# A change to a kernel

A Trainium2 kernel in Tile for eight cores. Each change is traced through the code before it is run; then its result is given, and at the end why.

## The inputs

From the reference program:

~~~python
kernel_name = 'mk_vit_tower_d1_tok_img1024_r4_e47d9e'
~~~

The reference program's inputs, by name, type and shape, before any split over the cores:

~~~text
x: bfloat16 [64, 3, 96, 96]
L0_tok_cls_token: bfloat16 [1, 1, 256]
L0_tok_cls_pos_embedding: bfloat16 [1, 1, 256]
L0_tok_ln1_g: bfloat16 [768]
L0_tok_ln1_b: bfloat16 [768]
L0_tok_W: bfloat16 [768, 256]
L0_tok_bias: bfloat16 [256]
L0_tok_ln2_g: bfloat16 [256]
L0_tok_ln2_b: bfloat16 [256]
L0_attn_Wqkv: bfloat16 [256, 768]
L0_attn_bqkv: bfloat16 [768]
L0_attn_Wout: bfloat16 [256, 256]
L0_attn_bout: bfloat16 [256]
L0_ffn_W1: bfloat16 [1024, 256]
L0_ffn_b1: bfloat16 [1024]
L0_ffn_W2: bfloat16 [256, 1024]
L0_ffn_b2: bfloat16 [256]
~~~

## The kernel

This version passes the check below. Parts that the changes do not touch are left out, as marked.

~~~python
from contextlib import ExitStack
import numpy as np
import ml_dtypes
import concourse.bass as bass
import concourse.tile as tile
from concourse import mybir
from concourse.libnrt import PhysicalAddress
from concourse.replica_groups import get_dma_mask_from_physical
ACT = mybir.ActivationFunctionType
ALU = mybir.AluOpType
AX = mybir.AxisListType
F32 = mybir.dt.float32
BF = mybir.dt.bfloat16
EPS = 1e-5
MAGIC = 12582912.0
B, NT, D, NH = 8, 37, 256, 16
TOK = B * NT
TILES = [(0, 111), (111, 111), (222, 74)]
PAD = 27
def input_shard_spec():
    return {"x": (("core_a", "core_b", "hbm"), None, None, None)}
def _tables():
# ... lines 23 to 27 left out
    pe = np.concatenate([np.sin(xv), np.cos(xv), np.sin(yv), np.cos(yv)], axis=1)
    pe37 = np.concatenate([np.zeros((1, 256)), pe], axis=0)
    inv = 1.0 / (f32(10000.0) ** (np.arange(0, 16, 2, dtype=f32) / f32(16)))
    fr = np.arange(37, dtype=f32)[:, None] * inv[None]
    emb = np.concatenate([fr, fr], axis=1)
# ... lines 33 to 38 left out
    nsel = -(p[:, None] == 1).astype(f32)
    cf = np.concatenate([cosT, sinT, hm, pe111, nsel], axis=1).astype(f32)
# ... lines 41 to 46 left out
    cb = np.concatenate([np.eye(128), rows, cosT, sinT], axis=1).astype(ml_dtypes.bfloat16)
    return cf, cb
def _phys_on_chip(arm, rank):
    want = arm.logical - arm.logical % 8 + rank
    base = arm.pa.phys - arm.pa.phys % 8
    for k in range(8):
        pa = PhysicalAddress.from_phys(base + k, arm.pa.node_id)
        if pa.to_logical() == want:
            return pa
    raise AssertionError
def kernel(tc, ins, outs):
    nc = tc.nc
    pe, ve, act, gp, sp = nc.tensor, nc.vector, nc.scalar, nc.gpsimd, nc.sync
    cf_np, cb_np = _tables()
    cf_d = nc.inline_tensor(cf_np, name="cf_table")
    cb_d = nc.inline_tensor(cb_np, name="cb_table")
    x, out = ins["x"], outs[0]
    A = lambda n: ins[n]
    out_rows = out[:, :, :].rearrange("b n d -> (b n) d")
    with (
        tc.sbuf_pool(name="sb", bufs=1) as sb,
        tc.psum_pool(name="pm", bufs=2) as pm,
        tc.psum_pool(name="pw", bufs=1) as pw,
        ExitStack() as phase,
    ):
        act.preload_act_table_set("natural_log_exp_and_others")
        def S(shape, dt, name):
            return sb.tile(shape, dt, name=name)
        def P(shape, dt=F32):
            return pm.tile(shape, dt, name="mm")
# ... lines 77 to 82 stand in the diff
        g1 = S([128, 2, 3], BF, "g1")
        bl1 = S([128, 2, 3], BF, "bl1")
        cb = S([128, cb_np.shape[1]], BF, "cb")
        cf = S([128, cf_np.shape[1]], F32, "cf")
        xv = x.rearrange("b c (t r) w -> c b t (r w)", r=8)
        onesb = S([128, 512], BF, "onesb")
        ve.memset(onesb[:], 1.0)
        sp.dma_start(out=Wt[:].rearrange("p t c d -> p t (c d)"), in_=A("L0_tok_W").rearrange("(t p c) d -> p t (c d)", p=128, c=3))
        act.dma_start(out=cb[:], in_=cb_d[:, :])
        sp.dma_start(out=X[:, 0, :], in_=xv[0])
        act.dma_start(out=X[:, 1, :], in_=xv[1])
# ... lines 94 to 121 stand in the diff
        cosH, sinH = cb[:, 350:387], cb[:, 387:424]
        cosT, sinT, hm = cf[:, 0:37], cf[:, 37:74], cf[:, 74:82]
        peT = cf[0:111, 82:338]
        nsel = cf[0:2, 338:339]
        ones1 = onesb[0:1, 0:128]
        ones2 = onesb[0:2, 0:111]
        onesc = onesb[:, 0:1]
        epsc = S([128, 1], F32, "epsc")
        ve.memset(epsc[:], EPS)
        XP = TOK + 37
        xT = S([128, 6, XP], BF, "xT")
        xsq = S([128, 6, XP], BF, "xsq")
        ve.memset(xT[:].rearrange("p k (b n) -> p k b n", n=NT)[:, :, :, 0:1], 0.0)
        for t_ in (xT, xsq):
            ve.memset(t_[:, :, TOK:], 0.0)
        aT = S([128, 2, TOK + PAD], BF, "aT")
        qT = S([128, 2, TOK + PAD], BF, "qT")
        kT = S([128, 2, TOK + PAD], BF, "kT")
        for t_ in (aT, qT, kT):
            ve.memset(t_[:, :, TOK:], 0.0)
        km = S([128, 2, 8, TOK + PAD], BF, "km")
# ... lines 143 to 207 stand in the diff
                for j in range(6):
                    pe.matmul(stp[:, k_, i : i + 1], lhsT=t_[:, j, 111 * i : 111 * i + 111], rhs=onesc, start=(j == 0), stop=(j == 5))
        sums = S([111, 3], F32, "sums")
        ve.tensor_copy(out=sums[:], in_=stp[:, 0, :])
        musq = S([111, 3], F32, "musq")
# ... lines 213 to 301 stand in the diff
            Wf = (W1, W2)[w][:].rearrange("p a b -> p (a b)")
            k_ = slice(1024 * half, 1024 * half + 1024)
            ta, tb = TA[w]
            ve.tensor_scalar(out=ta[:], in0=Wf[:, k_], scalar1=TH[w][:, 0:1], scalar2=None, op0=ALU.is_gt)
            ve.tensor_scalar(out=tb[:], in0=Wf[:, k_], scalar1=TH[w][:, 1:2], scalar2=None, op0=ALU.is_lt)
            ve.tensor_tensor(out=TB[w][:, k_], in0=ta[:], in1=tb[:], op=ALU.subtract)
        T1T = S([128, 2, 1024], BF, "T1T")
        T2T = S([128, 8, 256], BF, "T2T")
        t1v = TB[0][:].rearrange("p (a b) -> p a b", a=8)
        t2v = TB[1][:].rearrange("p (a b) -> p a b", a=2)
        def turn1(a0, c):
            ps = P([128, 4, 128], BF)
            for a_ in range(4):
                pe.transpose(ps[:, a_, :], t1v[:, a0 + a_, 128 * c : 128 * c + 128], ident)
            act.copy(T1T[:, c, 128 * a0 : 128 * a0 + 512], ps[:].rearrange("p a b -> p (a b)"))
        def turn2(a_, k0):
            ps = P([128, 4, 128], BF)
# ... lines 319 to 327 stand in the diff
        def qk_mm(which, c):
            col = 256 * which + 128 * c
            r_ = []
            for Wm in (Wqkv, Wrot):
                t_ = pE.tile([128, 512], F32, name="z")[:, 0:TOK]
                for kk in range(2):
                    pe.matmul(t_, lhsT=Wm[:, kk, col : col + 128], rhs=aT[:, kk, 0:TOK], start=(kk == 0), stop=(kk == 1))
                r_.append(t_)
            return r_
        qk = {(w, c): qk_mm(w, c) for w, c in ((1, 0), (1, 1), (0, 0))}
        for c in range(2):
            j = 2 + c
            pq, pr = qk[1, c]
            t1, t2 = S([128, TOK], BF, f"t1{j}"), S([128, TOK], BF, f"t2{j}")
            ve.scalar_tensor_tensor(out=v_(t1[:]), in0=v_(pq), scalar=bqc[:, j : j + 1], in1=cosB, op0=ALU.add, op1=ALU.mult)
            ve.scalar_tensor_tensor(out=v_(t2[:]), in0=v_(pr), scalar=brc[:, j : j + 1], in1=sinB, op0=ALU.add, op1=ALU.mult)
            ve.tensor_tensor(out=kT[:, c, 0:TOK], in0=t1[:], in1=t2[:], op=ALU.add)
        qk[0, 1] = qk_mm(0, 1)
        QB = {}
        for c in range(2):
            for k, (src, bias) in enumerate(zip(qk[0, c], (bqc, brc))):
                QB[c, k] = S([128, TOK], BF, f"qb{c}{k}")
                act.activation(out=QB[c, k][:], in_=src, func=ACT.Identity, bias=bias[:, c : c + 1])
        for v in range(8):
            o_, i_, s_ = km[:, :, v, 0:TOK], kT[:, :, 0:TOK], hm[:, v : v + 1]
            if v in (1, 3, 5):
                act.activation(out=o_, in_=i_, func=ACT.Copy, scale=s_)
            elif v == 7:
                gp.tensor_scalar(out=o_, in0=i_, scalar1=s_, scalar2=1.0, op0=ALU.mult, op1=ALU.mult)
            else:
                ve.tensor_scalar(out=o_, in0=i_, scalar1=s_, scalar2=None, op0=ALU.mult)
        for c in range(2):
            t1, t2 = S([128, TOK], BF, f"t1{c}"), S([128, TOK], BF, f"t2{c}")
# ... lines 361 to 377 stand in the diff
        pA = phase.enter_context(tc.psum_pool(name="pA", bufs=1, reuse_waits="tile"))
        atT = S([128, 2, TOK], BF, "atT")
        NMT, AT, AN = {}, {}, {}
        def score(g):
            for c in range(2):
                Sp = pS.tile([128, 512], F32, name="Sp")
                for i in range(2):
                    b = 2 * g + i
                    pe.matmul(Sp[64 * i : 64 * i + 64, 0:296], lhsT=qT[:, c, NT * b : NT * b + 64], rhs=km[:, c, :, NT * b : NT * b + 37], start=True, stop=True)
                ve.tensor_reduce(out=NM[g][:, 8 * c : 8 * c + 8], in_=Sp[:, 0:296].rearrange("p (h n) -> p h n", n=NT), axis=AX.X, op=ALU.max, negate=True)
        def turn_max(g):
            ps = PW([128, 128], BF)
            pe.transpose(ps[:], NM[g][:], ident)
            NMT[g] = S([128, 128], BF, f"nmT{g}")
            act.copy(NMT[g][:], ps[:])
        def scoreT(g, i):
            b = 2 * g + i
            st = pT.tile([128, 8, NT], F32, name="st")
            for c in range(2):
                for v in range(8):
                    pe.matmul(st[64 * c : 64 * c + 64, v, :], lhsT=sel[:, 8 * c + v, :], rhs=NMT[g][:, 64 * i : 64 * i + 37], start=True, stop=False)
                    pe.matmul(st[64 * c : 64 * c + 37, v, :], lhsT=km[:, c, v, NT * b : NT * b + 37], rhs=qT[:, c, NT * b : NT * b + 37], start=False, stop=True)
            act.activation(out=PT[:, b, 0:296], in_=st[:].rearrange("p h n -> p (h n)"), func=ACT.Exp, scale=0.25)
        def pv(g):
            at = pA.tile([128, 8, 34], F32, name="at")
            for i in range(2):
                b = 2 * g + i
                for v in range(8):
                    pe.matmul(at[64 * i : 64 * i + 64, v, :], lhsT=PT[:, b, NT * v : NT * v + 64], rhs=Vb[:, b, v, :], start=True, stop=True)
            AT[g] = at
        def norm(g):
            atv = AT[g][:].rearrange("p v (c e) -> p c v e", e=17)
            rc = S([128, 2, 8], F32, f"rc{g}")
            ve.reciprocal(out=rc[:].unsqueeze(3), in_=atv[:, :, :, 16:17])
            an = S([128, 2, 8, 16], BF, f"an{g}")
            ve.tensor_tensor(out=an[:], in0=atv[:, :, :, 0:16], in1=rc[:].unsqueeze(3).to_broadcast([128, 2, 8, 16]), op=ALU.mult)
            AN[g] = an
        def turn_out(g):
            ps = PW([128, 2, 128], BF)
            for c in range(2):
                pe.transpose(ps[:, c, :], AN[g][:, c].rearrange("p v e -> p (v e)"), ident)
            act.copy(
# ... lines 420 to 553 stand in the diff
                root = _phys_on_chip(arm, 0)
                if r == 0:
                    cc.wait_entry_barrier(synchronizes=[])
                    total = sum(bin(get_dma_mask_from_physical(_phys_on_chip(arm, s).phys, root.phys)).count("1") for s in range(1, 8))
                    for i in range(3):
                        cc.wait_inc(cc.sems[i], total, acquire=[land[i][:]])
                else:
                    for i in range(3):
                        cc.remote_dma(
                            land[i][:, r - 1, :], O[i][:], remote_sem=cc.sems[i], pid=root.pnc, routing_id=root.rid,
                            dma_engine_mask=get_dma_mask_from_physical(arm.pa.phys, root.phys),
                        )
        for i, (t0, n) in enumerate(TILES):
            dst = out_rows[TOK:, :].rearrange("(r m) d -> m r d", m=TOK)[t0 : t0 + n]
            sp.dma_start(out=dst, in_=land[i][:])
~~~

## The check

Each version is built for the chip and then run in the instruction-level simulator with its race detector on. The run must end, and the outputs must be finite and agree with the reference within bounds. A version can fail by a data race, a semaphore race, a deadlock, NaN or inf, wrong values, a read of memory that it has not written, or a refusal by the build. The simulator fills memory that was never written with NaN and refuses most reads of bytes that still belong to an earlier tile. Tile gives a tile its slot at its first write; tiles of one tag take their slots in the order in which the code first writes them, while other ready work may be reordered; a deadlock over slots is found when the kernel is built.

## Change 1, to the kernel above

~~~diff
--- before.py
+++ after.py
@@ -77,6 +77,9 @@
         def PW(shape, dt=F32):
             return pw.tile(shape, dt, name="pw")
         pE = phase.enter_context(tc.psum_pool(name="pE", bufs=5))
+        ET = mybir.EngineType
+        man = ExitStack()
+        man.enter_context(tc.manual_schedule(engines={ET.PE, ET.DVE, ET.Activation, ET.Pool}))
         X = S([96, 3, 768], BF, "X")
         Xr = S([96, 3, 6, 128], BF, "Xr")
         Wt = S([128, 2, 3, 256], BF, "Wt")
@@ -94,28 +97,30 @@
         sp.dma_start(out=X[:, 2, :], in_=xv[2])
         gp.dma_start(out=g1[:], in_=A("L0_tok_ln1_g").rearrange("(t p c) -> p t c", p=128, c=3))
         gp.dma_start(out=bl1[:], in_=A("L0_tok_ln1_b").rearrange("(t p c) -> p t c", p=128, c=3))
-        vecs = {}
-        for n in ("L0_tok_bias", "L0_tok_ln2_g", "L0_attn_bout", "L0_ffn_b2"):
-            vecs[n] = S([1, 256], BF, "v" + n)
-            gp.dma_start(out=vecs[n][:], in_=A(n).rearrange("(o d) -> o d", o=1))
         v3 = S([3, 256], BF, "v3")
+        vecs = {n: S([1, 256], BF, "v" + n) for n in ("L0_tok_bias", "L0_tok_ln2_g", "L0_attn_bout", "L0_ffn_b2")}
+        bq6 = S([6, 128], BF, "bq6")
+        b1r = S([2, 1024], BF, "b1r")
+        Wqkv = S([128, 2, 768], BF, "Wqkv")
+        Wout = S([128, 2, 256], BF, "Wout")
+        W1 = S([128, 8, 256], BF, "W1")
+        W2 = S([128, 2, 1024], BF, "W2")
+        row = lambda n: A(n).rearrange("(o d) -> o d", o=1)
+        act.dma_start(out=vecs["L0_tok_bias"][:], in_=row("L0_tok_bias"))
+        sp.dma_start(out=vecs["L0_tok_ln2_g"][:], in_=row("L0_tok_ln2_g"))
         gp.dma_start(out=v3[0:1, :], in_=A("L0_tok_cls_token").rearrange("a o d -> (a o) d"))
         gp.dma_start(out=v3[1:2, :], in_=A("L0_tok_cls_pos_embedding").rearrange("a o d -> (a o) d"))
-        gp.dma_start(out=v3[2:3, :], in_=A("L0_tok_ln2_b").rearrange("(o d) -> o d", o=1))
-        bq6 = S([6, 128], BF, "bq6")
+        gp.dma_start(out=v3[2:3, :], in_=row("L0_tok_ln2_b"))
         gp.dma_start(out=bq6[:], in_=A("L0_attn_bqkv").rearrange("(o d) -> o d", d=128))
-        b1r = S([2, 1024], BF, "b1r")
+        act.dma_start(out=cf[:], in_=cf_d[:, :])
+        sp.dma_start(out=Wqkv[:], in_=A("L0_attn_Wqkv").rearrange("(c p) d -> p c d", p=128))
+        sp.dma_start(out=Wout[:], in_=A("L0_attn_Wout").rearrange("(c p) d -> p c d", p=128))
+        gp.dma_start(out=vecs["L0_attn_bout"][:], in_=row("L0_attn_bout"))
+        gp.dma_start(out=vecs["L0_ffn_b2"][:], in_=row("L0_ffn_b2"))
+        sp.dma_start(out=W1[:], in_=A("L0_ffn_W1").rearrange("(c p) d -> p c d", p=128))
+        sp.dma_start(out=W2[:], in_=A("L0_ffn_W2").rearrange("(c p) d -> p c d", p=128))
         for o_ in range(2):
-            act.dma_start(out=b1r[o_ : o_ + 1, :], in_=A("L0_ffn_b1").rearrange("(o d) -> o d", o=1))
-        act.dma_start(out=cf[:], in_=cf_d[:, :])
-        Wqkv = S([128, 2, 768], BF, "Wqkv")
-        sp.dma_start(out=Wqkv[:], in_=A("L0_attn_Wqkv").rearrange("(c p) d -> p c d", p=128))
-        Wout = S([128, 2, 256], BF, "Wout")
-        sp.dma_start(out=Wout[:], in_=A("L0_attn_Wout").rearrange("(c p) d -> p c d", p=128))
-        W1 = S([128, 8, 256], BF, "W1")
-        sp.dma_start(out=W1[:], in_=A("L0_ffn_W1").rearrange("(c p) d -> p c d", p=128))
-        W2 = S([128, 2, 1024], BF, "W2")
-        sp.dma_start(out=W2[:], in_=A("L0_ffn_W2").rearrange("(c p) d -> p c d", p=128))
+            sp.dma_start(out=b1r[o_ : o_ + 1, :], in_=row("L0_ffn_b1"))
         ident = cb[:, 0:128]
         sel3 = cb[0:3, 128:239]
         selp = cb[0:1, 239:350]
@@ -143,65 +148,66 @@
         ve.memset(km[:, :, :, TOK:], 0.0)
         onesF = S([128, 128], F32, "onesF")
         ve.memset(onesF[:], 1.0)
-        NM = []
-        for g in range(4):
-            nm = S([128, 128], BF, f"nm{g}")
+        NM = [S([128, 128], BF, f"nm{g}") for g in range(4)]
+        for nm in NM:
             ve.memset(nm[:], 0.0)
-            NM.append(nm)
+        F16 = mybir.dt.float16
+        m1536 = S([128, 1], F32, "m1536")
+        ve.memset(m1536[:], -1536.0)
         Wrot = S([128, 2, 512], BF, "Wrot")
         wv_ = Wqkv[:, :, 0:512].rearrange("p c (h d two) -> p c h d two", d=8, two=2)
         wr_ = Wrot[:].rearrange("p c (h two d) -> p c h two d", d=8, two=2)
+        br4 = S([4, 128], BF, "br4")
+        b4 = bq6[0:4, :].rearrange("p (h d two) -> p h d two", d=8, two=2)
+        r4 = br4[:].rearrange("p (h two d) -> p h two d", d=8, two=2)
+        sel = S([128, 16, 64], BF, "sel")
+        Vb = S([128, B, 8, 34], BF, "Vb")
+        PT = S([128, B, 8 * NT + PAD], BF, "PT")
+        ident16 = S([128, 128], F16, "ident16")
+        gp.memset(sel[:], 0.0)
+        gp.tensor_copy(out=sel[:, :, 0:NT], in_=ident[:, 0:16].unsqueeze(2).to_broadcast([128, 16, NT]))
+        gp.tensor_scalar(out=r4[:, :, 0, :], in0=b4[:, :, :, 1], scalar1=-1.0, scalar2=1.0, op0=ALU.mult, op1=ALU.mult)
+        gp.tensor_copy(out=r4[:, :, 1, :], in_=b4[:, :, :, 0])
         for c in range(2):
             gp.tensor_scalar(out=wr_[:, c, :, 0, :], in0=wv_[:, c, :, :, 1], scalar1=-1.0, scalar2=1.0, op0=ALU.mult, op1=ALU.mult)
             gp.tensor_copy(out=wr_[:, c, :, 1, :], in_=wv_[:, c, :, :, 0])
-        br4 = S([4, 128], BF, "br4")
-        b4 = bq6[0:4, :].rearrange("p (h d two) -> p h d two", d=8, two=2)
-        r4 = br4[:].rearrange("p (h two d) -> p h two d", d=8, two=2)
-        gp.tensor_scalar(out=r4[:, :, 0, :], in0=b4[:, :, :, 1], scalar1=-1.0, scalar2=1.0, op0=ALU.mult, op1=ALU.mult)
-        gp.tensor_copy(out=r4[:, :, 1, :], in_=b4[:, :, :, 0])
-        sel = S([128, 16, 64], BF, "sel")
-        gp.memset(sel[:], 0.0)
-        gp.tensor_copy(out=sel[:, :, 0:NT], in_=ident[:, 0:16].unsqueeze(2).to_broadcast([128, 16, NT]))
-        Vb = S([128, B, 8, 34], BF, "Vb")
         gp.memset(Vb[:], 0.0)
         for hh in range(2):
             gp.memset(Vb[64 * hh : 64 * hh + 37, :, :, 17 * hh + 16 : 17 * hh + 17], 1.0)
-        PT = S([128, B, 8 * NT + PAD], BF, "PT")
         gp.memset(PT[:, :, 8 * NT :], 1.0)
-        F16 = mybir.dt.float16
-        ident16 = S([128, 128], F16, "ident16")
         gp.tensor_copy(out=ident16[:], in_=ident)
-        m1536 = S([128, 1], F32, "m1536")
-        ve.memset(m1536[:], -1536.0)
-        mhalf = S([111, 1], F32, "mhalf")
-        ve.memset(mhalf[:], -0.5)
-        def warm(k):
-            w_ = pE.tile([128, 512], F32, name="z")
+        def warm(w_, k):
             for _ in range(k):
                 pe.matmul(w_[:], lhsT=onesb[:, 0:128], rhs=onesb[:], start=True, stop=True)
-        warm(7)
+        warm(pE.tile([128, 512], F32, name="z"), 6)
         csp = PW([128, 256])
         for j in range(6):
             pe.matmul(csp[:], lhsT=g1[:, j % 2, j // 2 : j // 2 + 1].to_broadcast([128, 128]), rhs=Wt[:, j % 2, j // 2, :], start=(j == 0), stop=(j == 5))
         gU, gW = S([128, 6, 256], BF, "gU"), S([128, 6, 256], BF, "gW")
-        for j in range(6):
-            ve.tensor_scalar(out=gU[:, j, :], in0=Wt[:, j % 2, j // 2, :], scalar1=g1[:, j % 2, j // 2 : j // 2 + 1], scalar2=None, op0=ALU.mult)
         CSn = S([128, 256], BF, "CSn")
         act.activation(out=CSn[:], in_=csp[:], func=ACT.Copy, scale=-1.0 / 768.0)
+        for c, js in enumerate(((0, 1, 2), (3, 4), (5,))):
+            for j in js:
+                ve.tensor_scalar(out=gU[:, j, :], in0=Wt[:, j % 2, j // 2, :], scalar1=g1[:, j % 2, j // 2 : j // 2 + 1], scalar2=None, op0=ALU.mult)
+            ve.tensor_copy(out=Xr[:, c].rearrange("p w (r e) -> p w r e", r=8), in_=X[:, c, :].rearrange("p (r w e) -> p w r e", r=8, w=6))
+        zps = []
         for c in range(3):
-            ve.tensor_copy(out=Xr[:, c].rearrange("p w (r e) -> p w r e", r=8), in_=X[:, c, :].rearrange("p (r w e) -> p w r e", r=8, w=6))
-            ps = P([128, 6, 96], BF)
+            ps = pE.tile([128, 6, 96], BF, name="z") if c == 2 else P([128, 6, 96], BF)
             for w in range(6):
                 pe.transpose(ps[:, w, :], Xr[:, c, w], ident[0:96, 0:96])
             src = ps[:].rearrange("p w (b h t) -> p t b h w", b=8, h=6)
-            for t in range(2):
-                dst = xT[:, 2 * c + t, 0:TOK].rearrange("p (b n) -> p b n", n=NT)[:, :, 1:].rearrange("p b (h w) -> p b h w", h=6)
-                if t:
-                    ve.tensor_copy(out=dst, in_=src[:, t])
-                else:
-                    act.copy(dst, src[:, t])
+            dst = [xT[:, 2 * c + t, 0:TOK].rearrange("p (b n) -> p b n", n=NT)[:, :, 1:].rearrange("p b (h w) -> p b h w", h=6) for t in range(2)]
+            act.copy(dst[0], src[:, 0])
             ve.tensor_tensor(out=gW[:, 2 * c : 2 * c + 2, :], in0=gU[:, 2 * c : 2 * c + 2, :], in1=CSn[:].unsqueeze(1).to_broadcast([128, 2, 256]), op=ALU.add)
-            ve.tensor_tensor(out=xsq[:, 2 * c : 2 * c + 2, 0:TOK], in0=xT[:, 2 * c : 2 * c + 2, 0:TOK], in1=xT[:, 2 * c : 2 * c + 2, 0:TOK], op=ALU.mult)
+            ve.tensor_copy(out=dst[1], in_=src[:, 1])
+        for c in range(3):
+            act.activation(out=xsq[:, 2 * c, 0:TOK], in_=xT[:, 2 * c, 0:TOK], func=ACT.Square)
+            ve.tensor_tensor(out=xsq[:, 2 * c + 1, 0:TOK], in0=xT[:, 2 * c + 1, 0:TOK], in1=xT[:, 2 * c + 1, 0:TOK], op=ALU.mult)
+        zps = [pE.tile([128, 512], F32, name="z") for _ in range(3)]
+        for c in range(3):
+            for i, (t0, n) in enumerate(TILES):
+                for j in (2 * c, 2 * c + 1):
+                    pe.matmul(zps[i][0:n, 0:256], lhsT=xT[:, j, t0 : t0 + n], rhs=gW[:, j, :], start=(j == 0), stop=(j == 5))
         stp = P([111, 2, 3])
         for k_, t_ in enumerate((xT, xsq)):
             for i in range(3):
@@ -213,89 +219,125 @@
         ve.scalar_tensor_tensor(out=musq[:], in0=sums[:], scalar=1.0 / 768.0**2, in1=sums[:], op0=ALU.mult, op1=ALU.mult)
         var1 = S([111, 3], F32, "var1")
         ve.scalar_tensor_tensor(out=var1[:], in0=stp[:, 1, :], scalar=1.0 / 768.0, in1=musq[:], op0=ALU.mult, op1=ALU.subtract)
-        lnv = S([111, 3], F32, "lnv")
-        act.activation(out=lnv[:], in_=var1[:], func=ACT.Ln, bias=epsc[0:111, :])
-        sd = S([111, 3], F32, "sd")
-        act.activation(out=sd[:], in_=lnv[:], func=ACT.Exp, scale=0.5)
-        e2 = S([111, 3], F32, "e2")
-        ve.tensor_scalar(out=e2[:], in0=var1[:], scalar1=EPS, scalar2=EPS * EPS, op0=ALU.mult, op1=ALU.add)
         bw = PW([128, 256])
         for j in range(6):
             pe.matmul(bw[:], lhsT=bl1[:, j % 2, j // 2 : j // 2 + 1].to_broadcast([128, 128]), rhs=Wt[:, j % 2, j // 2, :], start=(j == 0), stop=False)
         pe.matmul(bw[:], lhsT=ones1, rhs=vecs["L0_tok_bias"][:], start=False, stop=True)
         bW = S([128, 256], F32, "bW")
         act.copy(bW[:], bw[:])
-        g2p = PW([111, 256])
+        lnv = S([111, 3], F32, "lnv")
+        act.activation(out=lnv[:], in_=var1[:], func=ACT.Ln, bias=epsc[0:111, :])
+        sd = S([111, 3], F32, "sd")
+        act.activation(out=sd[:], in_=lnv[:], func=ACT.Exp, scale=0.5)
+        g2p = P([111, 256])
         pe.matmul(g2p[:], lhsT=selp, rhs=vecs["L0_tok_ln2_g"][:], start=True, stop=True)
         G2 = S([111, 256], F32, "G2")
         act.copy(G2[:], g2p[:])
         adp = PW([111, 256])
         pe.matmul(adp[:], lhsT=sel3, rhs=v3[:], start=True, stop=True)
         ADD = S([111, 256], F32, "ADD")
-        ve.tensor_tensor(out=ADD[:], in0=adp[:], in1=peT, op=ALU.add)
+        e2 = S([111, 3], F32, "e2")
         bqc, brc = S([128, 6], F32, "bqc"), S([128, 4], F32, "brc")
-        for src, dst, n in ((bq6, bqc, 6), (br4, brc, 4)):
-            ps = PW([128, 8], BF)
-            pe.transpose(ps[:, 0:n], src[:], ident[0:n, 0:n])
-            ve.tensor_copy(out=dst[:], in_=ps[:, 0:n])
-        def rsqrt(out_, var, bias, n, w, tag, sc=-0.5):
-            l = S([128, w], F32, "ln" + tag)
+        bvb = S([128, 2], BF, "bvb")
+        BO, B2 = S([111, 256], F32, "BO"), S([111, 256], F32, "B2")
+        def rsqrt(out_, var, bias, n, tag):
+            l = S([128, 1], F32, "ln" + tag)
             act.activation(out=l[0:n, :], in_=var, func=ACT.Ln, bias=bias)
-            act.activation(out=out_, in_=l[0:n, :], func=ACT.Exp, scale=sc)
+            act.activation(out=out_, in_=l[0:n, :], func=ACT.Exp, scale=-0.5)
         def stats(src, n, tag):
             st = S([128, 6], F32, "st" + tag)
             ve.bn_stats(out=st[0:n, :], in_=src)
             mv = S([128, 2], F32, "mv" + tag)
             ve.bn_aggr(out=mv[0:n, :], in_=st[0:n, :])
             return mv
-        HB = []
-        for i, (t0, n) in enumerate(TILES):
-            zp = pE.tile([128, 512], F32, name="z")
-            for j in range(6):
-                pe.matmul(zp[0:n, 0:256], lhsT=xT[:, j, t0 : t0 + n], rhs=gW[:, j, :], start=(j == 0), stop=(j == 5))
-            zs = S([111, 256], F32, f"zs{i}")
-            ve.scalar_tensor_tensor(out=zs[0:n, :], in0=bW[0:n, :], scalar=sd[0:n, i : i + 1], in1=zp[0:n, 0:256], op0=ALU.mult, op1=ALU.add)
-            mv = stats(zs[0:n, :], n, f"b{i}")
-            r2 = S([111, 1], F32, f"r2{i}")
-            rsqrt(r2[0:n, :], mv[0:n, 1:2], e2[0:n, i : i + 1], n, 1, f"b{i}")
-            u = S([111, 256], F32, f"u{i}")
-            ve.scalar_tensor_tensor(out=u[0:n, :], in0=zs[0:n, :], scalar=mv[0:n, 0:1], in1=G2[0:n, :], op0=ALU.subtract, op1=ALU.mult)
-            h = S([111, 256], F32, f"h{i}")
-            ve.scalar_tensor_tensor(out=h[0:n, :], in0=u[0:n, :], scalar=r2[0:n, :], in1=ADD[0:n, :], op0=ALU.mult, op1=ALU.add)
-            HB.append(h)
-            mv = stats(h[0:n, :], n, f"c{i}")
-            r3 = S([111, 1], F32, f"r3{i}")
-            rsqrt(r3[0:n, :], mv[0:n, 1:2], epsc[0:n, :], n, 1, f"c{i}")
-            a = S([111, 256], BF, f"a{i}")
-            ve.tensor_scalar(out=a[0:n, :], in0=h[0:n, :], scalar1=mv[0:n, 0:1], scalar2=r3[0:n, :], op0=ALU.subtract, op1=ALU.mult)
+        TN = [n for _, n in TILES]
+        tl = lambda w, dt, nm: [S([111, w], dt, f"{nm}{i}") for i in range(3)]
+        ZS, U, H, AA, R2, R3, HB = tl(256, F32, "zs"), tl(256, F32, "u"), tl(256, F32, "h"), tl(256, BF, "a"), tl(1, F32, "r2"), tl(1, F32, "r3"), tl(256, F32, "hb")
+        MV2, MV3 = {}, {}
+        def f_zs(i):
+            n = TN[i]
+            ve.scalar_tensor_tensor(out=ZS[i][0:n, :], in0=bW[0:n, :], scalar=sd[0:n, i : i + 1], in1=zps[i][0:n, 0:256], op0=ALU.mult, op1=ALU.add)
+        def f_s2(i):
+            n = TN[i]
+            MV2[i] = stats(ZS[i][0:n, :], n, f"b{i}")
+            rsqrt(R2[i][0:n, :], MV2[i][0:n, 1:2], e2[0:n, i : i + 1], n, f"b{i}")
+        def f_u(i):
+            n = TN[i]
+            ve.scalar_tensor_tensor(out=U[i][0:n, :], in0=ZS[i][0:n, :], scalar=MV2[i][0:n, 0:1], in1=G2[0:n, :], op0=ALU.subtract, op1=ALU.mult)
+        def f_h(i):
+            n = TN[i]
+            ve.scalar_tensor_tensor(out=H[i][0:n, :], in0=U[i][0:n, :], scalar=R2[i][0:n, :], in1=ADD[0:n, :], op0=ALU.mult, op1=ALU.add)
+            gp.tensor_tensor(out=HB[i][0:n, :], in0=H[i][0:n, :], in1=BO[0:n, :], op=ALU.add)
+        def f_s3(i):
+            n = TN[i]
+            MV3[i] = stats(H[i][0:n, :], n, f"c{i}")
+            rsqrt(R3[i][0:n, :], MV3[i][0:n, 1:2], epsc[0:n, :], n, f"c{i}")
+        def f_a(i):
+            t0, n = TILES[i]
+            ve.tensor_scalar(out=AA[i][0:n, :], in0=H[i][0:n, :], scalar1=MV3[i][0:n, 0:1], scalar2=R3[i][0:n, :], op0=ALU.subtract, op1=ALU.mult)
+        def f_t(i):
+            t0, n = TILES[i]
             ps = P([128, 2, 112], BF)
             for c in range(2):
-                pe.transpose(ps[:, c, 0:n], a[0:n, 128 * c : 128 * c + 128], ident[0:n, 0:n])
+                pe.transpose(ps[:, c, 0:n], AA[i][0:n, 128 * c : 128 * c + 128], ident[0:n, 0:n])
             act.copy(aT[:, :, t0 : t0 + n], ps[:, :, 0:n])
-        WS, TH = [], []
-        for tag, W in (("1", W1), ("2", W2)):
-            Wf = W[:].rearrange("p a b -> p (a b)")
-            junk = S([128, 2048], BF, "junk" + tag)
-            ab = S([128, 4], F32, "ab" + tag)
-            tp = PW([128, 1])
-            for k in range(4):
-                act.activation(out=junk[:, 512 * k : 512 * k + 512], in_=Wf[:, 512 * k : 512 * k + 512], func=ACT.Abs, accum_out=ab[:, k : k + 1])
-                pe.matmul(tp[:], lhsT=onesF[:], rhs=ab[:, k : k + 1], start=(k == 0), stop=(k == 3))
-            ws = S([128, 1], F32, "ws" + tag)
-            ve.tensor_scalar(out=ws[:], in0=tp[:], scalar1=1.0 / 262144.0, scalar2=EPS, op0=ALU.mult, op1=ALU.max)
-            th = S([128, 2], F32, "th" + tag)
-            ve.tensor_scalar(out=th[:, 0:1], in0=ws[:], scalar1=0.5, scalar2=None, op0=ALU.mult)
-            ve.tensor_scalar(out=th[:, 1:2], in0=ws[:], scalar1=-0.5, scalar2=None, op0=ALU.mult)
-            WS.append(ws)
-            TH.append(th)
+        AB = [S([128, 4], F32, f"ab{w}") for w in range(2)]
+        WS, TH = [S([128, 1], F32, f"ws{w}") for w in range(2)], [S([128, 2], F32, f"th{w}") for w in range(2)]
+        junk = S([128, 2048], BF, "junk")
+        def w_abs(w, k):
+            Wf = (W1, W2)[w][:].rearrange("p a b -> p (a b)")[:, 512 * k : 512 * k + 512]
+            act.activation(out=junk[:, 512 * k : 512 * k + 512], in_=Wf, func=ACT.Abs, accum_out=AB[w][:, k : k + 1])
+        def w_thr(w):
+            tp = PW([128, 4])
+            pe.matmul(tp[:], lhsT=onesF[:], rhs=AB[w][:], start=True, stop=True)
+            sm = S([128, 1], F32, f"sm{w}")
+            ve.tensor_reduce(out=sm[:], in_=tp[:], axis=AX.X, op=ALU.add)
+            ve.tensor_scalar(out=WS[w][:], in0=sm[:], scalar1=1.0 / 262144.0, scalar2=EPS, op0=ALU.mult, op1=ALU.max)
+            ve.tensor_scalar(out=TH[w][:, 0:1], in0=WS[w][:], scalar1=0.5, scalar2=None, op0=ALU.mult)
+            ve.tensor_scalar(out=TH[w][:, 1:2], in0=WS[w][:], scalar1=-0.5, scalar2=None, op0=ALU.mult)
         ws1, ws2 = WS
-        rws = S([2, 1], F32, "rws")
-        ve.reciprocal(out=rws[:], in_=ws1[0:2, :])
-        b1f, b1h, b1t, b1p = S([2, 1024], F32, "b1f"), S([2, 1024], BF, "b1h"), S([2, 1024], F32, "b1t"), S([2, 1024], BF, "b1p")
-        gp.tensor_scalar(out=b1f[:], in0=b1r[:], scalar1=rws[:], scalar2=1.0, op0=ALU.mult, op1=ALU.mult)
-        gp.tensor_copy(out=b1h[:], in_=b1f[:])
-        gp.tensor_tensor(out=b1t[:], in0=b1h[:], in1=nsel.to_broadcast([2, 1024]), op=ALU.mult)
-        gp.tensor_tensor(out=b1p[:], in0=b1f[:], in1=b1t[:], op=ALU.add)
+        f_zs(0)
+        f_zs(1)
+        ve.tensor_scalar(out=e2[:], in0=var1[:], scalar1=EPS, scalar2=EPS * EPS, op0=ALU.mult, op1=ALU.add)
+        f_s2(0)
+        f_s2(1)
+        f_u(0)
+        f_zs(2)
+        ve.tensor_tensor(out=ADD[:], in0=adp[:], in1=peT, op=ALU.add)
+        w_abs(0, 0)
+        for src, dst, n in ((bq6, bqc, 6), (br4, brc, 4)):
+            ps = PW([128, 8], BF)
+            pe.transpose(ps[:, 0:n], src[:], ident[0:n, 0:n])
+            ve.tensor_copy(out=dst[:], in_=ps[:, 0:n])
+        ve.tensor_copy(out=bvb[:], in_=bqc[:, 4:6])
+        bop = PW([111, 256])
+        for c in range(2):
+            pe.matmul(bop[:], lhsT=bvb[:, c : c + 1].to_broadcast([128, 111]), rhs=Wout[:, c, :], start=(c == 0), stop=False)
+        pe.matmul(bop[:], lhsT=ones1[:, 0:111], rhs=vecs["L0_attn_bout"][:], start=False, stop=True)
+        f_h(0)
+        f_u(1)
+        f_s2(2)
+        act.copy(BO[:], bop[:])
+        f_s3(0)
+        f_h(1)
+        b2p = PW([111, 256])
+        pe.matmul(b2p[:], lhsT=ones1[:, 0:111], rhs=vecs["L0_ffn_b2"][:], start=True, stop=True)
+        act.copy(B2[:], b2p[:])
+        f_u(2)
+        f_s3(1)
+        wz = pE.tile([128, 512], F32, name="z")
+        warm(wz, 16)
+        f_a(0)
+        f_t(0)
+        w_abs(0, 1)
+        f_h(2)
+        f_a(1)
+        f_s3(2)
+        warm(wz, 4)
+        f_t(1)
+        f_a(2)
+        warm(wz, 4)
+        f_t(2)
         TB = [S([128, 2048], BF, "T" + tag) for tag in "12"]
         TA = [[S([128, 1024], BF, f"t{q_}{tag}") for q_ in "ab"] for tag in "12"]
         def compare(w, half):
@@ -319,9 +361,6 @@
             for k in range(4):
                 pe.transpose(ps[:, k, :], t2v[:, a_, 128 * (k0 + k) : 128 * (k0 + k) + 128], ident)
             act.copy(T2T[:, k0 : k0 + 4, 128 * a_ : 128 * a_ + 128], ps[:])
-        man = ExitStack()
-        ET = mybir.EngineType
-        man.enter_context(tc.manual_schedule(engines={ET.PE, ET.DVE, ET.Activation}))
         cosB, sinB = (t_.unsqueeze(1).to_broadcast([128, B, NT]) for t_ in (cosT, sinT))
         cosHB, sinHB = (t_.unsqueeze(1).to_broadcast([128, B, NT]) for t_ in (cosH, sinH))
         v_ = lambda T: T.rearrange("p (b n) -> p b n", n=NT)
@@ -361,17 +400,19 @@
             ve.tensor_tensor(out=v_(t1[:]), in0=v_(QB[c, 0][:]), in1=cosHB, op=ALU.mult)
             ve.tensor_tensor(out=v_(t2[:]), in0=v_(QB[c, 1][:]), in1=sinHB, op=ALU.mult)
             ve.tensor_tensor(out=qT[:, c, 0:TOK], in0=t1[:], in1=t2[:], op=ALU.add)
-        for b0 in (0, 4):
+        def v_mm(b0):
             vp = P([128, 4, 128])
             for b in range(b0, b0 + 4):
                 for hh in range(2):
                     for kk in range(2):
                         pe.matmul(vp[64 * hh : 64 * hh + 37, b - b0, :], lhsT=aT[:, kk, NT * b : NT * b + 37], rhs=Wqkv[:, kk, 512 + 128 * hh : 640 + 128 * hh], start=(kk == 0), stop=(kk == 1))
-            for hh in range(2):
-                act.copy(
-                    Vb[64 * hh : 64 * hh + 37, b0 : b0 + 4, :, 17 * hh : 17 * hh + 16],
-                    vp[64 * hh : 64 * hh + 37].rearrange("p b (h d) -> p b h d", d=16),
-                )
+            return vp
+        def v_copy(vp, b0, hh):
+            act.copy(
+                Vb[64 * hh : 64 * hh + 37, b0 : b0 + 4, :, 17 * hh : 17 * hh + 16],
+                vp[64 * hh : 64 * hh + 37].rearrange("p b (h d) -> p b h d", d=16),
+            )
+        vps = [v_mm(0), v_mm(4)]
         phase.close()
         pS = phase.enter_context(tc.psum_pool(name="pS", bufs=2, reuse_waits="tile"))
         pT = phase.enter_context(tc.psum_pool(name="pT", bufs=2, reuse_waits="tile"))
@@ -420,134 +461,223 @@
                 atT[:, :, 74 * g : 74 * g + 74].rearrange("p c (i n) -> p c i n", n=NT),
                 ps[:].rearrange("p c (i n) -> p c i n", i=2)[:, :, :, 0:37],
             )
+        xqT = S([128, 2, TOK], BF, "xqT")
+        H2, H2B, XN, XR, XQ, AM, R4 = tl(256, F32, "h2_"), tl(256, F32, "h2b"), tl(256, F32, "xn"), tl(256, F32, "xr"), tl(256, BF, "xq"), tl(4, F32, "am"), tl(1, F32, "r4")
+        OP, MV4 = {}, {}
+        def proj(i):
+            t0, n = TILES[i]
+            op = (PW if i == 2 else P)([111, 256])
+            for c in range(2):
+                pe.matmul(op[0:n, :], lhsT=atT[:, c, t0 : t0 + n], rhs=Wout[:, c, :], start=(c == 0), stop=(c == 1))
+            OP[i] = op
+        def a_h(i):
+            n = TN[i]
+            ve.tensor_tensor(out=H2[i][0:n, :], in0=OP[i][0:n, :], in1=HB[i][0:n, :], op=ALU.add)
+            gp.tensor_tensor(out=H2B[i][0:n, :], in0=H2[i][0:n, :], in1=B2[0:n, :], op=ALU.add)
+        def a_s(i):
+            n = TN[i]
+            MV4[i] = stats(H2[i][0:n, :], n, f"d{i}")
+            rsqrt(R4[i][0:n, :], MV4[i][0:n, 1:2], epsc[0:n, :], n, f"d{i}")
+        def a_n(i):
+            n = TN[i]
+            am, xn = AM[i], XN[i]
+            ve.tensor_scalar(out=xn[0:n, :], in0=H2[i][0:n, :], scalar1=MV4[i][0:n, 0:1], scalar2=R4[i][0:n, :], op0=ALU.subtract, op1=ALU.mult)
+            ve.tensor_reduce(out=am[0:n, 0:1], in_=xn[0:n, :], axis=AX.X, op=ALU.max, apply_absolute_value=True)
+        def a_m(i):
+            n = TN[i]
+            am = AM[i]
+            ve.tensor_scalar(out=am[0:n, 1:2], in0=am[0:n, 0:1], scalar1=EPS, scalar2=1.0 / 127.0, op0=ALU.max, op1=ALU.mult)
+        def a_r(i):
+            n = TN[i]
+            ve.reciprocal(out=AM[i][0:n, 2:3], in_=AM[i][0:n, 1:2])
+        def a_q1(i):
+            n = TN[i]
+            ve.tensor_scalar(out=XR[i][0:n, :], in0=XN[i][0:n, :], scalar1=AM[i][0:n, 2:3], scalar2=MAGIC, op0=ALU.mult, op1=ALU.add)
+        def a_q2(i):
+            n = TN[i]
+            ve.tensor_scalar(out=XQ[i][0:n, :], in0=XR[i][0:n, :], scalar1=MAGIC, scalar2=AM[i][0:n, 1:2], op0=ALU.subtract, op1=ALU.mult)
         score(0)
         score(1)
         turn_max(0)
+        turn_max(1)
+        w_abs(0, 2)
         scoreT(0, 0)
+        w_abs(0, 3)
         scoreT(0, 1)
-        turn_max(1)
+        for hh in range(2):
+            v_copy(vps[0], 0, hh)
         score(2)
+        w_thr(0)
+        rws = S([2, 1], F32, "rws")
+        ve.reciprocal(out=rws[:], in_=ws1[0:2, :])
+        b1f, b1h, b1t, b1p = S([2, 1024], F32, "b1f"), S([2, 1024], BF, "b1h"), S([2, 1024], F32, "b1t"), S([2, 1024], BF, "b1p")
+        gp.tensor_scalar(out=b1f[:], in0=b1r[:], scalar1=rws[:], scalar2=1.0, op0=ALU.mult, op1=ALU.mult)
+        gp.tensor_copy(out=b1h[:], in_=b1f[:])
+        gp.tensor_tensor(out=b1t[:], in0=b1h[:], in1=nsel.to_broadcast([2, 1024]), op=ALU.mult)
+        gp.tensor_tensor(out=b1p[:], in0=b1f[:], in1=b1t[:], op=ALU.add)
         compare(0, 0)
         scoreT(1, 0)
         pv(0)
+        turn_max(2)
+        scoreT(1, 1)
+        for hh in range(2):
+            v_copy(vps[1], 4, hh)
         norm(0)
-        scoreT(1, 1)
-        turn_max(2)
         score(3)
+        compare(0, 1)
+        w_abs(1, 0)
+        w_abs(1, 1)
+        turn_out(0)
+        pv(1)
+        turn_max(3)
+        norm(1)
+        scoreT(2, 0)
+        w_abs(1, 2)
         turn1(0, 0)
         turn1(0, 1)
-        pv(1)
-        norm(1)
-        compare(0, 1)
-        turn_out(0)
-        scoreT(2, 0)
         scoreT(2, 1)
-        turn_max(3)
+        w_abs(1, 3)
+        turn_out(1)
+        proj(0)
+        w_thr(1)
+        pv(2)
+        a_h(0)
+        compare(1, 0)
+        scoreT(3, 0)
+        a_s(0)
         turn1(4, 0)
         turn1(4, 1)
-        compare(1, 0)
-        pv(2)
         norm(2)
-        turn_out(1)
-        scoreT(3, 0)
         scoreT(3, 1)
+        turn_out(2)
+        proj(1)
         compare(1, 1)
+        pv(3)
+        a_n(0)
+        a_h(1)
+        a_m(0)
+        norm(3)
+        a_s(1)
         turn2(0, 0)
         turn2(0, 4)
-        pv(3)
-        norm(3)
-        turn_out(2)
-        turn2(1, 0)
-        turn2(1, 4)
+        a_r(0)
         turn_out(3)
-        man.close()
-        bvb = S([128, 2], BF, "bvb")
-        ve.tensor_copy(out=bvb[:], in_=bqc[:, 4:6])
-        bop = PW([111, 256])
-        for c in range(2):
-            pe.matmul(bop[:], lhsT=bvb[:, c : c + 1].to_broadcast([128, 111]), rhs=Wout[:, c, :], start=(c == 0), stop=False)
-        pe.matmul(bop[:], lhsT=ones1[:, 0:111], rhs=vecs["L0_attn_bout"][:], start=False, stop=True)
-        BO = S([111, 256], F32, "BO")
-        act.copy(BO[:], bop[:])
-        b2p = PW([111, 256])
-        pe.matmul(b2p[:], lhsT=ones1[:, 0:111], rhs=vecs["L0_ffn_b2"][:], start=True, stop=True)
-        B2 = S([111, 256], F32, "B2")
-        act.copy(B2[:], b2p[:])
-        HBO = []
-        for i, (t0, n) in enumerate(TILES):
-            hb = S([111, 256], F32, f"hb{i}")
-            gp.tensor_tensor(out=hb[0:n, :], in0=HB[i][0:n, :], in1=BO[0:n, :], op=ALU.add)
-            HBO.append(hb)
-        OP = []
-        for i, (t0, n) in enumerate(TILES):
-            op = (PW if i == 2 else P)([111, 256])
-            for c in range(2):
-                pe.matmul(op[0:n, :], lhsT=atT[:, c, t0 : t0 + n], rhs=Wout[:, c, :], start=(c == 0), stop=(c == 1))
-            OP.append(op)
+        a_q1(0)
+        proj(2)
+        a_q2(0)
+        a_h(2)
+        a_n(1)
+        a_s(2)
+        a_m(1)
+        act.preload_act_table_set("gelu_and_others")
+        a_r(1)
         phase.close()
         pF = phase.enter_context(tc.psum_pool(name="pF", bufs=2, reuse_waits="tile"))
         pG = phase.enter_context(tc.psum_pool(name="pG", bufs=1, reuse_waits="tile"))
-        xqT = S([128, 2, TOK], BF, "xqT")
-        H2B = []
-        for i, (t0, n) in enumerate(TILES):
-            h2 = S([111, 256], F32, f"h2{i}")
-            ve.tensor_tensor(out=h2[0:n, :], in0=OP[i][0:n, :], in1=HBO[i][0:n, :], op=ALU.add)
-            h2b = S([111, 256], F32, f"h2b{i}")
-            gp.tensor_tensor(out=h2b[0:n, :], in0=h2[0:n, :], in1=B2[0:n, :], op=ALU.add)
-            H2B.append(h2b)
-            mv = stats(h2[0:n, :], n, f"d{i}")
-            r = S([111, 1], F32, f"r4{i}")
-            ve_ = S([111, 1], F32, f"ve{i}")
-            ve.tensor_scalar(out=ve_[0:n, :], in0=mv[0:n, 1:2], scalar1=EPS, scalar2=None, op0=ALU.add)
-            gp.tensor_tensor(out=r[0:n, :], in0=ve_[0:n, :], in1=mhalf[0:n, :], op=ALU.pow)
-            xn = S([111, 256], F32, f"xn{i}")
-            ve.tensor_scalar(out=xn[0:n, :], in0=h2[0:n, :], scalar1=mv[0:n, 0:1], scalar2=r[0:n, :], op0=ALU.subtract, op1=ALU.mult)
-            am = S([111, 4], F32, f"am{i}")
-            ve.tensor_reduce(out=am[0:n, 0:1], in_=xn[0:n, :], axis=AX.X, op=ALU.max, apply_absolute_value=True)
-            ve.tensor_scalar(out=am[0:n, 1:2], in0=am[0:n, 0:1], scalar1=EPS, scalar2=1.0 / 127.0, op0=ALU.max, op1=ALU.mult)
-            ve.reciprocal(out=am[0:n, 2:3], in_=am[0:n, 1:2])
-            xr = S([111, 256], F32, f"xr{i}")
-            ve.tensor_scalar(out=xr[0:n, :], in0=xn[0:n, :], scalar1=am[0:n, 2:3], scalar2=MAGIC, op0=ALU.mult, op1=ALU.add)
-            xq = S([111, 256], BF, f"xq{i}")
-            ve.tensor_scalar(out=xq[0:n, :], in0=xr[0:n, :], scalar1=MAGIC, scalar2=am[0:n, 1:2], op0=ALU.subtract, op1=ALU.mult)
+        def a_t(i):
+            t0, n = TILES[i]
             ps = pG.tile([128, 2, 112], BF, name="xt")
             for c in range(2):
-                pe.transpose(ps[:, c, 0:n], xq[0:n, 128 * c : 128 * c + 128], ident[0:n, 0:n])
+                pe.transpose(ps[:, c, 0:n], XQ[i][0:n, 128 * c : 128 * c + 128], ident[0:n, 0:n])
             act.copy(xqT[:, :, t0 : t0 + n], ps[:, :, 0:n])
-        land = [S([n, 7, 256], BF, f"land{i}") for i, (t0, n) in enumerate(TILES)]
-        for l in land:
-            gp.memset(l[:], 0.0)
-        O = []
-        for i, (t0, n) in enumerate(TILES):
-            g = S([111, 1024], BF, f"g{i}")
-            gs = S([111, 6], F32, f"gs{i}")
-            for k in range(2):
-                cols = slice(512 * k, 512 * k + 512)
-                ps = pF.tile([111, 512], F32, name="f1")
-                for c in range(2):
-                    pe.matmul(ps[0:n, :], lhsT=xqT[:, c, t0 : t0 + n], rhs=T1T[:, c, cols], start=(c == 0), stop=False)
-                pe.matmul(ps[0:n, :], lhsT=ones2[:, 0:n], rhs=b1p[:, cols], start=False, stop=True)
-                act.activation(out=g[0:n, cols], in_=ps[0:n, :], func=ACT.Gelu, scale=ws1[0:n, :])
-                ve.tensor_reduce(out=gs[0:n, k : k + 1], in_=g[0:n, cols], axis=AX.X, op=ALU.max, apply_absolute_value=True)
-            ve.tensor_scalar(out=gs[0:n, 2:3], in0=gs[0:n, 0:1], scalar1=gs[0:n, 1:2], scalar2=EPS, op0=ALU.max, op1=ALU.max)
-            ve.tensor_scalar(out=gs[0:n, 3:4], in0=gs[0:n, 2:3], scalar1=1.0 / 127.0, scalar2=None, op0=ALU.mult)
+        G, GS, GQ, GQT, GT, FP, O = tl(1024, BF, "g"), tl(6, F32, "gs"), tl(1024, F16, "gq"), [S([128, 8, 112], BF, f"gqT{i}") for i in range(3)], {}, {}, [S([n, 256], BF, f"o{i}") for i, (_, n) in enumerate(TILES)]
+        def b_f1(i, k):
+            t0, n = TILES[i]
+            cols = slice(512 * k, 512 * k + 512)
+            ps = pF.tile([111, 512], F32, name="f1")
+            pe.matmul(ps[0:n, :], lhsT=ones2[:, 0:n], rhs=b1p[:, cols], start=True, stop=False)
+            for c in range(2):
+                pe.matmul(ps[0:n, :], lhsT=xqT[:, c, t0 : t0 + n], rhs=T1T[:, c, cols], start=False, stop=(c == 1))
+            act.activation(out=G[i][0:n, cols], in_=ps[0:n, :], func=ACT.Gelu, scale=ws1[0:n, :])
+        def b_red(i, k):
+            n = TN[i]
+            gs = GS[i]
+            ve.tensor_reduce(out=gs[0:n, k : k + 1], in_=G[i][0:n, 512 * k : 512 * k + 512], axis=AX.X, op=ALU.max, apply_absolute_value=True)
+            if k == 0:
+                ve.tensor_scalar(out=gs[0:n, 2:3], in0=gs[0:n, 0:1], scalar1=EPS, scalar2=None, op0=ALU.max)
+        def b_s1(i):
+            n = TN[i]
+            gs = GS[i]
+            ve.tensor_scalar(out=gs[0:n, 3:4], in0=gs[0:n, 1:2], scalar1=gs[0:n, 2:3], scalar2=1.0 / 127.0, op0=ALU.max, op1=ALU.mult)
+        def b_s2(i):
+            n = TN[i]
+            gs = GS[i]
             ve.reciprocal(out=gs[0:n, 4:5], in_=gs[0:n, 3:4])
-            ve.tensor_scalar(out=gs[0:n, 5:6], in0=gs[0:n, 3:4], scalar1=ws2[0:n, :], scalar2=None, op0=ALU.mult)
-            gq = S([111, 1024], F16, f"gq{i}")
-            ve.tensor_scalar(out=gq[0:n, :], in0=g[0:n, :], scalar1=gs[0:n, 4:5], scalar2=1536.0, op0=ALU.mult, op1=ALU.add)
+        def b_q(i):
+            n = TN[i]
+            ve.tensor_scalar(out=GQ[i][0:n, :], in0=G[i][0:n, :], scalar1=GS[i][0:n, 4:5], scalar2=1536.0, op0=ALU.mult, op1=ALU.add)
+        def b_t(i):
+            n = TN[i]
             tp = pG.tile([128, 8, 112], F16, name="gt")
             for hc in range(8):
-                pe.transpose(tp[:, hc, 0:n], gq[0:n, 128 * hc : 128 * hc + 128], ident16[0:n, 0:n])
-            gqT = S([128, 8, 112], BF, f"gqT{i}")
-            act.activation(out=gqT[:, 0:4, 0:n], in_=tp[:, 0:4, 0:n], func=ACT.Identity, bias=m1536[:])
-            ve.tensor_scalar(out=gqT[:, 4:8, 0:n], in0=tp[:, 4:8, 0:n], scalar1=1536.0, scalar2=None, op0=ALU.subtract)
-            fp = pG.tile([111, 256], F32, name="fp")
+                pe.transpose(tp[:, hc, 0:n], GQ[i][0:n, 128 * hc : 128 * hc + 128], ident16[0:n, 0:n])
+            GT[i] = tp
+        def b_e(i):
+            n = TN[i]
+            act.activation(out=GQT[i][:, 0:4, 0:n], in_=GT[i][:, 0:4, 0:n], func=ACT.Identity, bias=m1536[:])
+            ve.tensor_scalar(out=GQT[i][:, 4:8, 0:n], in0=GT[i][:, 4:8, 0:n], scalar1=1536.0, scalar2=None, op0=ALU.subtract)
+        def b_s3(i):
+            n = TN[i]
+            ve.tensor_scalar(out=GS[i][0:n, 5:6], in0=GS[i][0:n, 3:4], scalar1=ws2[0:n, :], scalar2=None, op0=ALU.mult)
+        def b_f2(i):
+            n = TN[i]
+            FP[i] = pG.tile([111, 256], F32, name="fp")
             for hc in range(8):
-                pe.matmul(fp[0:n, :], lhsT=gqT[:, hc, 0:n], rhs=T2T[:, hc, :], start=(hc == 0), stop=(hc == 7))
-            o = S([n, 256], BF, f"o{i}")
-            ve.scalar_tensor_tensor(out=o[:], in0=fp[0:n, :], scalar=gs[0:n, 5:6], in1=H2B[i][0:n, :], op0=ALU.mult, op1=ALU.add)
-            O.append(o)
-            act.dma_start(out=out_rows[t0 : t0 + n, :], in_=o[:])
+                pe.matmul(FP[i][0:n, :], lhsT=GQT[i][:, hc, 0:n], rhs=T2T[:, hc, :], start=(hc == 0), stop=(hc == 7))
+        def b_o(i):
+            t0, n = TILES[i]
+            ve.scalar_tensor_tensor(out=O[i][:], in0=FP[i][0:n, :], scalar=GS[i][0:n, 5:6], in1=H2B[i][0:n, :], op0=ALU.mult, op1=ALU.add)
+            sp.dma_start(out=out_rows[t0 : t0 + n, :], in_=O[i][:])
+        a_t(0)
+        a_q1(1)
+        turn2(1, 0)
+        turn2(1, 4)
+        a_q2(1)
+        b_f1(0, 0)
+        a_n(2)
+        b_f1(0, 1)
+        a_m(2)
+        a_t(1)
+        a_r(2)
+        a_q1(2)
+        b_red(0, 0)
+        a_q2(2)
+        b_f1(1, 0)
+        b_red(0, 1)
+        b_f1(1, 1)
+        b_s1(0)
+        a_t(2)
+        b_s2(0)
+        b_red(1, 0)
+        b_q(0)
+        b_f1(2, 0)
+        b_red(1, 1)
+        b_t(0)
+        b_s1(1)
+        b_s3(0)
+        b_s2(1)
+        b_e(0)
+        b_f1(2, 1)
+        b_f2(0)
+        b_q(1)
+        b_red(2, 0)
+        b_t(1)
+        b_o(0)
+        b_e(1)
+        b_red(2, 1)
+        b_f2(1)
+        b_s1(2)
+        b_s3(1)
+        b_s2(2)
+        b_q(2)
+        b_t(2)
+        b_o(1)
+        b_s3(2)
+        b_e(2)
+        b_f2(2)
+        b_o(2)
+        man.close()
+        land = [S([n, 7, 256], BF, f"land{i}") for i, (t0, n) in enumerate(TILES)]
         with tc.collective(replica_groups=[list(range(8))], shared_outs=[l[:] for l in land], sems=3) as cc:
             for arm in tc.SwitchCoreId([mybir.EngineType.Pool], n=128):
                 r = arm.logical % 8
~~~

### Trace

1. Hunks in order.
   - Head: `tc.manual_schedule(engines={ET.PE, ET.DVE, ET.Activation, ET.Pool})` opens before the first tile. Pool joins the set, and the block ends at a `man.close()` after `b_o(2)`.
   - Loads: small vectors and weights move between the sp, act and gp queues.
   - Setup: Pool work on `sel`, `br4`, `Wrot`, `Vb`, `PT` is reordered; `mhalf` goes.
   - Front: gU, Xr, xT, xsq are regrouped; `zps` becomes three held tiles of tag "z"; `g2p` moves from pool pw to pm.
   - Front norms become `f_zs` to `f_t`; `HB` now means h plus `BO`; `bop` and `b2p` move forward.
   - Thresholds: `w_abs` and `w_thr`, with a [128, 4] PSUM tile.
   - V: two held tiles `vps`, with separate copies.
   - Attention and tail: reordered calls, `a_*` and `b_*` helpers, ACT rsqrt in place of Pool `pow`, and the gelu table preloaded.
   - End: `land` loses its `gp.memset`.

2. Moved loads. `vecs`, `v3`, `bq6`, `b1r`, `cf`, `Wqkv`, `Wout`, `W1`, `W2` each still have one load (two rows for `b1r`, three for `v3`) placed before every reader. `br4` is written by Pool from `bq6` before its transpose. `onesb` is set before `warm`. These close at the printed DMA lines.

3. Banks at the front: pm 2, pw 1, pE 5, which is 8. Tag "z" runs: z1 warm, z2 the c == 2 transposes ([128, 6, 96] in 2 bytes is 1152 B, within 2048), z3 to z5 `zps`. `wz` is z6 and takes z1's slot, whose only accessors are the six warm matmuls. `qk` then takes z7 to z14. z12, the second tile of (0, 0), needs a slot such as z7's, which DVE frees by `t1`; that instruction needs only z7 and `bqc`. The z3 to z5 readers are `f_zs(0)`, `f_zs(1)`, `f_zs(2)`, all earlier. No cycle appears.

4. pw, one slot. `csp` ends at `CSn`, `bw` at `bW`. `adp` ends at the `ADD` add, which now stands after `f_zs(2)`; the next pw tile is the `bq6` transpose just after it. Then come the `br4` transpose, `bop`, ended by `act.copy(BO[:], bop[:])`, and `b2p`, which is first written after that copy. The slot order holds.

5. pm, two slots. After `ps` for c = 0 and 1 come `stp` (last read by `var1`), `g2p`, and three `f_t` tiles. Then `vps[0]` and `vps[1]` take both slots. Their last reads are the `v_copy` calls around `scoreT(0, 1)` and `scoreT(1, 1)`, and the next pm tile is in `turn1(0, 0)`, later than both. `proj(1)` holds a slot until `a_h(1)`; `turn2(0, 0)` follows it. No slot is asked for before its freeing line.

6. First reads of the renamed front buffers, walked in call order. `f_zs(0)` reads `bW` (written), `sd` (written), `zps[0]`. `f_s2(0)` reads `e2`, written the line before. `f_u(0)` reads `G2`, copied earlier, and `MV2[0]`. `ADD` is written before `f_h(0)`.

   The remaining operand is `BO`. Inside `f_h` stands `gp.tensor_tensor(out=HB[i][0:n, :], in0=H[i][0:n, :], in1=BO[0:n, :], op=ALU.add)`. Is `BO` filled before i = 0? Printed order after the `bop` matmuls: `f_h(0)`, `f_u(1)`, `f_s2(2)`, `act.copy(BO[:], bop[:])`, `f_s3(0)`, `f_h(1)`.

7. Is there another writer of `BO`? `BO, B2 = S([111, 256], F32, "BO"), S([111, 256], F32, "B2")` only names the tile. The removed tail held the old `act.copy(BO[:], bop[:])`, and there it stood before the Pool adds. In the new code the only write is the ACT copy, three calls after `f_h(0)`.

   Dependencies are traced in code order, so the Pool read at i = 0 has no producer; the later ACT write is at most a write after a read and waits for Pool. `BO` is not even given a slot before its first write. The read covers rows 0 to 110 and all 256 columns. For i = 1 and i = 2 the copy has already been traced, so only tile 0 is hit.

8. The consequence, if the read were let through. `HB[0]` would hold NaN, `a_h(0)` would add it into `H2[0]`, and rows 0 to 110 of the core's output would follow. The read itself comes first, so the failure is met there and not at the output.

9. `B2` by the same test: `act.copy(B2[:], b2p[:])` stands after `f_h(1)`, and its first reader is the Pool add in `a_h(0)`, in the attention section. That order is right.

10. Thresholds. `w_abs(0, 0..3)` precede `w_thr(0)`, and `w_abs(1, 0..3)` precede `w_thr(1)`. `compare(0, 0)` follows `w_thr(0)` and `compare(1, 0)` follows `w_thr(1)`. Four columns summed by `tensor_reduce` equal the old accumulation over four matmuls. `rws` reads `ws1` after its write, and the `b1p` chain on Pool is in order.

11. Attention. pA has one slot: `pv(1)` follows `norm(0)`, `pv(2)` follows `norm(1)`, `pv(3)` follows `norm(2)`. `proj(0)` reads atT columns 0 to 110, written by `turn_out(0)` (0 to 73) and `turn_out(1)` (74 to 147). `proj(1)` needs up to 221, reached by `turn_out(2)`. `proj(2)` needs up to 295, reached by `turn_out(3)`. These close.

12. Tail. Banks: pm 2, pw 1, pF 2, pG three tags of one, again 8. `b_t(1)` follows `b_e(0)`, and `b_f2(1)` is traced before `b_e(2)` but after `b_o(0)`, which frees "fp". `b_t(2)` follows `b_e(1)`. In `b_f1` the bias matmul now carries `start=True` and the last product carries `stop`, on one bank. `gs` column 2 is written under k == 0 before `b_s1` reads it.

13. `land`. The memset is gone, and the last loop stores `land[i][:]` outside the rank test. On ranks 1 to 7 no printed line writes the local `land`; `remote_dma` targets the root. A second read of unwritten bytes is therefore printed, although whether non-root rows are judged is not shown. It comes much later than step 7.

14. Weighing. The `BO` read at `f_h(0)` lies on every core and every schedule, because its producer follows it in the code. The `land` read is later and on seven cores only. The forecast is a failure by a read of memory that was never written, at the Pool add into `HB[0]`; a NaN result would be only the later face of the same fault.

Verdict before the run: it reads memory that it has not written, or goes out of bounds (chance of passing: 4 in 100).

### Result

The version read memory that it had not written, or went out of bounds.

~~~text
concourse.bass_interp.WorkerFailure: Worker process crashed during simulation: 1 (exit code 1), 2 (exit code 1), 3 (exit code 1), 4 (exit code 1), 5 (exit code 1), 6 (exit code 1), 7 (exit code 1), 8 (exit code 1)
Worker 1 raised RuntimeError: Attempt to read data for sbuf tensor BO_349 (id: 59) accessed memory that's uninitialized
(The other workers' errors are in this exception's `raised`, and on stderr.)
~~~

## Trying a fix

Step 7 already found this fault: the message's `BO_349` is the tile `BO`, which the Pool add in `f_h(0)` reads before `act.copy(BO[:], bop[:])` is traced. All eight workers crashed; the printed text is worker 1's. Step 13's `land` read is the same slip, so its `gp.memset` returns as well.

~~~diff
--- before.py
+++ after.py
@@ -315,8 +315,8 @@
             pe.matmul(bop[:], lhsT=bvb[:, c : c + 1].to_broadcast([128, 111]), rhs=Wout[:, c, :], start=(c == 0), stop=False)
         pe.matmul(bop[:], lhsT=ones1[:, 0:111], rhs=vecs["L0_attn_bout"][:], start=False, stop=True)
+        act.copy(BO[:], bop[:])
         f_h(0)
         f_u(1)
         f_s2(2)
-        act.copy(BO[:], bop[:])
         f_s3(0)
         f_h(1)
@@ -679,4 +679,6 @@
         man.close()
         land = [S([n, 7, 256], BF, f"land{i}") for i, (t0, n) in enumerate(TILES)]
+        for l in land:
+            gp.memset(l[:], 0.0)
         with tc.collective(replica_groups=[list(range(8))], shared_outs=[l[:] for l in land], sems=3) as cc:
             for arm in tc.SwitchCoreId([mybir.EngineType.Pool], n=128):
~~~

The copy now precedes all three Pool adds, and its matmuls need only `bvb`, `Wout` and the bias row, all earlier, so ACT cannot wait in a cycle. The memset gives ranks 1 to 7 defined bytes and precedes the collective that shares `land`, as in the passing kernel. No tile is added. The risk left is a second fault in the long reordered tail, which the crash may have hidden. Chance of passing: 83 in 100.

The patched version passed the check.

The pass confirms that the patched version runs clean in the simulator; it was not run on a chip. The patch cures the `BO` fault; ACT now copies `BO` before the activations of `f_s2(2)`. The try calls the `land` read "the same slip", which is wrong: for `BO` the read was moved ahead of its write, while for `land` the change removed the write. The forecast's "its matmuls need only `bvb`, `Wout` and the bias row" omits `ones1`, which is also set earlier.

## Why change 1 failed

The deciding rule, from the description of Tile, is that a read is ordered only after writes traced before it; a write traced later can only wait for the read. In the first passing kernel the same Pool adds were protected by their place after `act.copy(BO[:], bop[:])`.

A chip would be harmed too: by the code, the add would take whatever stale bytes the slot held into `HB[0]` and then `H2[0]` (not run).

The trace in hindsight. The forecast was right, and steps 6 and 7 decided it. Two slips did not touch the verdict. Step 1 says that weights move between queues, but `Wqkv`, `Wout`, `W1` and `W2` stay on `sp` and only their place changes. Step 3 says that the first `t1` needs only z7 and `bqc`, but it also reads `cosB`, a view of the loaded `cf`.

The result bears out step 8's last sentence: the read was refused before any NaN reached an output. All eight workers crashed, which likely bears out "on every core" in step 14, though only worker 1's text is printed.

Step 13's second read, `land` unwritten on ranks 1 to 7, was never reached in the failing run. The patched version restores `gp.memset(l[:], 0.0)` for all three `land` tiles, so whether the check would have refused that read alone stays untested.

To carry over. When a change folds an operation into a helper that is called earlier in a Tile kernel, take each operand that it reads and check that a write of those bytes is traced before the read in the helper's first call, not only before the read in its later calls.
